# A change to a kernel

A Trainium2 kernel in raw Bass. Each change is traced through the code before it is run; then its result is given, and at the end why.

## The inputs

From the reference program:

~~~python
kernel_name = 'mk_decoder_preln_d1_seqx_r8_e6a80b'
~~~

The reference program's inputs, by name, type and shape:

~~~text
x: float32 [8, 128, 256]
ctx_2048: float32 [8, 128, 256]
L0_attn_wq_codes: float32 [256, 2048]
L0_attn_wq_scales: float32 [8, 2048]
L0_attn_bq: float32 [2048]
L0_attn_wk_codes: float32 [256, 2048]
L0_attn_wk_scales: float32 [8, 2048]
L0_attn_bk: float32 [2048]
L0_attn_wv_codes: float32 [256, 2048]
L0_attn_wv_scales: float32 [8, 2048]
L0_attn_bv: float32 [2048]
L0_attn_wo_codes: float32 [2048, 256]
L0_attn_wo_scales: float32 [64, 256]
L0_attn_bo: float32 [256]
L0_xattn_time_decay: float32 [256]
L0_xattn_time_first: float32 [256]
L0_ffn_W1: float32 [7, 256, 256]
L0_ffn_Wg: float32 [7, 256, 256]
L0_ffn_W2: float32 [7, 256, 256]
L0_ffn_Ws1: float32 [256, 256]
L0_ffn_Wsg: float32 [256, 256]
L0_ffn_Ws2: float32 [256, 256]
L0_ffn_gate_w: float32 [256, 7]
L0_ffn_gate_b: float32 [7]
L0_ffn_biases: float32 [7]
~~~

## The kernel

This version passes the check below. Parts that the changes do not touch are left out, as marked.

~~~python
from contextlib import ExitStack
import concourse.bass as bass
from concourse import mybir
F32 = mybir.dt.float32
F32R = mybir.dt.float32r
ALU = mybir.AluOpType
ACT = mybir.ActivationFunctionType
AX = mybir.AxisListType
P = 128
NB, S, D = 8, 128, 256
HALF = 4
T = HALF * S
NH, DH = 16, 128
KT = D // P
NE, TOPK = 7, 3
EXP = NE + 1
BLK = 32
STEPS = 2 * NH
UNITS = 2 * EXP
PW = KT * 3 * 2 * DH
OW = 2 * D
HW = KT * 2 * D
SEG = S + 1
EPS = 1e-5
EMPTY = -1e38
RESET = -2e38
SCALE = float(DH) ** -0.5
C_BQ, C_BK, C_BV, C_DECAY, C_FIRST, C_GATE = 0, NH, 2 * NH, 3 * NH, 3 * NH + KT, 3 * NH + 2 * KT
C_ALL = C_GATE + KT * NE
R_BO, R_GB, R_BIAS = 0, D, D + NE
R_ALL = D + 2 * NE
PASSES = ((0, 0), (0, 1), (1, 0))
def need(eng, sem, count):
    if not (isinstance(count, int) and count <= 0):
        eng.wait_ge(sem, count)
def live(i, n):
    return not isinstance(i, int) or 0 <= i < n
STAGES = {
    "stats_a": (1, -3), "norm_a": (2, 0), "keys_T": (2, 0), "k_copy": (2, 1),
    "uk_add": (3, 1), "maxima": (5, 2), "decayed": (5, 2), "exponents": (5, 2), "exp_12": (6, 4),
    "exp_34": (7, 4), "values": (7, 4), "scans": (8, 6), "sums": (10, 8), "inverse_1": (11, 8),
    "inverse_2": (13, 9), "outputs_T": (14, 10), "add_y": (15, 11), "norm_b": (16, 13), "x3_T": (16, 13),
    "x3_copies": (17, 14), "gate_logits": (17, 14), "x3_split": (17, 14), "logits": (18, 15),
}
EARLY = ("stats_a", "norm_a", "keys_T", "k_copy")
ATTENTION_AT = {0: (36, 36), 1: (40, 44)}
EXPERTS_AT = {2: (4, 4), 3: (8, 16)}
GATE_PARTS = (2, 7, 6)
GATE_STEPS = sum(GATE_PARTS)
def beside(table, clock, stages, now):
    for pr, starts in table.items():
        for name, stage in stages.items():
            if STAGES[name][clock] + starts[name not in EARLY] == now:
                stage(pr)
def beside_attention(stages, m, s):
    beside(ATTENTION_AT, 0, stages, 2 * m + s)
def beside_experts(stages, u, s):
    beside(EXPERTS_AT, 1, stages, 4 * u + s)
def decoder_layer(nc, x_in, ctx_in, wqkv, sqkv, wo, so, wup, wdown, consts, rows, out):
    with ExitStack() as stack:
        def sb(name, shape, dt=F32):
            return stack.enter_context(nc.sbuf_tensor(name, shape, dt))
        def bank(name):
            return stack.enter_context(nc.psum_tensor(name, [P, 512], F32))
        def sem(name):
            return stack.enter_context(nc.semaphore(name))
        x = sb("x", [P, NB, D])
        ctxT = sb("ctxT", [P, KT, NB * S])
        cst = sb("cst", [P, C_ALL])
        row = sb("row", [P, R_ALL])
        ident = sb("ident", [P, P])
        xnT = [[sb(f"xnT{h}{s}", [P, KT, T], F32R) for s in "hl"] for h in range(2)]
        x3T = [[sb(f"x3T{h}{s}", [P, KT, T], F32R) for s in "hl"] for h in range(2)]
        w_st = [sb(f"w_st{i}", [P, PW]) for i in range(2)]
        s_st = [sb(f"s_st{i}", [P, PW]) for i in range(2)]
        wo_st = [sb(f"wo_st{i}", [P, OW]) for i in range(2)]
        so_st = [sb(f"so_st{i}", [P, OW]) for i in range(2)]
        w_s = [[sb(f"w_s{i}{s}", [P, PW], F32R) for s in "hl"] for i in range(2)]
        wo_s = [[sb(f"wo_s{i}{s}", [P, OW], F32R) for s in "hl"] for i in range(2)]
        q_s = [sb(f"q{s}", [P, T], F32R) for s in "hl"]
# ... lines 81 to 94 left out
        mhalf = sb("mhalf", [P, 2])
        segs = lambda name, n=1: sb(name, [P, n * KT * 2, SEG])
        decay, pp, ap, bp, vp = (segs(n) for n in ("decay", "pp", "ap", "bp", "vp"))
        kp = [segs(f"kp{i}") for i in range(2)]
        dd, ee = segs("dd", 4), segs("ee", 4)
        wneg = sb("wneg", [P, KT])
        uk, tq, num, den = (sb(n, [P, KT * 2, S]) for n in ("uk", "tq", "num", "den"))
# ... lines 102 to 115 left out
        first_in, first_mul, first_hi, first_lo = (
            [sem(f"first_{n}{c}") for c in "qkv"] for n in ("in", "mul", "hi", "lo"))
        cst_in, row_in, ctx_in_s = sem("cst_in"), sem("row_in"), sem("ctx_in")
        w_in = [sem(f"w_in{i}") for i in range(2)]
        wo_in = [sem(f"wo_in{i}") for i in range(2)]
        stored = sem("stored")
        w_mul, w_hi, w_lo, wo_mul, wo_hi, wo_lo = (sem(n) for n in (
            "w_mul", "w_hi", "w_lo", "wo_mul", "wo_hi", "wo_lo"))
        q_psum, k_psum, v_psum, s_psum, t_psum, o_psum, wo_psum = (sem(n) for n in (
            "q_psum", "k_psum", "v_psum", "s_psum", "t_psum", "o_psum", "wo_psum"))
        q_hi, k_hi, q_lo, k_lo, v_cp, e_done, pt_cp, o_hi, o_lo = (sem(n) for n in (
            "q_hi", "k_hi", "q_lo", "k_lo", "v_cp", "e_done", "pt_cp", "o_hi", "o_lo"))
        s_max, n_max, r_inv, p_norm, wo_add = (sem(n) for n in (
            "s_max", "n_max", "r_inv", "p_norm", "wo_add"))
        ln_st, ln_mv, ln_ve, ln_rs, ln_x = ([sem(f"{n}_{a}") for a in "ab"] for n in (
            "ln_st", "ln_mv", "ln_ve", "ln_rs", "ln_x"))
        ln_T = sem("ln_T")
        xn_hi, xn_lo, x_bo = sem("xn_hi"), sem("xn_lo"), sem("x_bo")
        idn, consts_done, pads, wneg_s, dec_s = (sem(n) for n in (
            "idn", "consts_done", "pads", "wneg", "dec"))
        k_cp, uk_cp, p_scan, t_cp, q_max, d12_sub, d34_sub, e12_exp, e34_exp, v_mul, a_scan, b_scan = (sem(n) for n in (
            "k_cp", "uk_cp", "p_scan", "t_cp", "q_max", "d12_sub", "d34_sub", "e12_exp", "e34_exp", "v_mul", "a_scan", "b_scan"))
        n1_s, n2_s, d1_s, num_s, den_s, rec_s, y_s, y_psum, x2_s = (sem(n) for n in (
# ... lines 139 to 144 left out
        def qkv(i, s, kt, mat, a, b):
            at = (mat * KT + kt) * 2 * DH
            return w_s[i][s][:, at + a:at + b]
        def by_block(scales):
            rows_, n = scales.shape
            return scales.rearrange("b (o n) -> b o n", o=1).broadcast_to([rows_, BLK, n])
        def matrix(t, mat):
            return t[:, mat * PW // 3:(mat + 1) * PW // 3]
        def up(i, s, kt, mat, mt):
            at = (kt * 2 + mat) * D + mt * P
            return w_s[i][s][:, at:at + P]
        def seg(t, i=0):
            return t[:, i * 2 * KT:(i + 1) * 2 * KT, 1:SEG]
        def before(t, i=0):
            return t[:, i * 2 * KT:(i + 1) * 2 * KT, 0:S]
        def flat(t, i=0):
            return t[:, i * 2 * KT:(i + 1) * 2 * KT, :].rearrange("p s t -> p (s t)")
        def b_bank(pr):
            return aux if pr < 2 else t_ps
        block = stack.enter_context(nc.Block())
        @block.sync
        def _(sp):
            def load_w(p, i, g):
                need(sp, w_lo, p - 2)
                sp.dma_start(w_st[i][:], wqkv[g]).then_inc(w_in[i], 16)
                sp.dma_start(s_st[i][:], by_block(sqkv[g])).then_inc(w_in[i], 16)
            def load_wo(p, i, g):
                need(sp, wo_lo, p - 1)
                sp.dma_start(wo_st[i][:], wo[g]).then_inc(wo_in[i], 16)
                sp.dma_start(so_st[i][:], by_block(so[g])).then_inc(wo_in[i], 16)
            def load_up(u, i, e):
                need(sp, w_lo, NH + u - 2)
                sp.dma_start(w_st[i][:, 0:HW], wup[e]).then_inc(w_in[i], 16)
            def load_down(u, i, e):
                need(sp, wo_lo, NH + u - 1)
                sp.dma_start(wo_st[i][:], wdown[e]).then_inc(wo_in[i], 16)
            sp.dma_start(x[:, 0:2, :], x_in[:, 0:2, :]).then_inc(x_in_s[0], 16)
            for mat in range(3):
                sp.dma_start(matrix(w_st[0], mat), matrix(wqkv[0], mat)).then_inc(first_in[mat], 16)
            load_wo(0, 0, 0)
            load_w(1, 1, 1)
# ... lines 186 to 188 left out
            for h in range(2):
                def two_pairs(t):
                    for k in range(2):
                        load_w(8 * h + 2 * t + 2 + k, k, 2 * t + 2 + k)
                        load_wo(8 * h + 2 * t + 1 + k, (1 + k) % 2, 2 * t + 1 + k)
# ... lines 194 to 196 left out
                if h == 0:
                    sp.dma_start(ctxT[:], ctx_in).then_inc(ctx_in_s, 16)
                    load_w(8, 0, 0)
                    load_wo(7, 1, 7)
# ... lines 201 to 226 left out
        def _(pool):
            def mul_w(p, i, it):
                need(pool, w_in[i], 32 * (it + i))
                pool.tensor_tensor(w_st[i][:], w_st[i][:], s_st[i][:], ALU.mult).then_inc(w_mul, 1)
            def lo_w(p, i, n=PW):
                need(pool, w_hi, p)
                pool.tensor_tensor(w_s[i][1][:, 0:n], w_st[i][:, 0:n], w_s[i][0][:, 0:n].bitcast(F32),
                                   ALU.subtract).then_inc(w_lo, 1)
            def mul_wo(p, i, it):
                need(pool, wo_in[i], 32 * (it + 1))
                pool.tensor_tensor(wo_st[i][:], wo_st[i][:], so_st[i][:], ALU.mult).then_inc(wo_mul, 1)
            def lo_wo(p, i):
                need(pool, wo_hi, p + 1)
                pool.tensor_tensor(wo_s[i][1][:], wo_st[i][:], wo_s[i][0][:].bitcast(F32),
                                   ALU.subtract).then_inc(wo_lo, 1)
            def rstd_of(a, k):
                need(pool, ln_ve[a], k + 1)
                need(pool, ln_x[a], k)
                pool.tensor_tensor(rstd[a][:], veps[a][:], mhalf[:], ALU.pow).then_inc(ln_rs[a], 1)
            def add_bo(pr, b):
                need(pool, ln_x[0], pr + 1)
                if pr == 0:
                    pool.wait_ge(row_in, 16)
                bo = row[:, R_BO:R_BO + D].rearrange("p (o d) -> p o d", o=1).broadcast_to([P, 2, D])
                pool.tensor_tensor(x[:, b:b + 2, :], x[:, b:b + 2, :], bo, ALU.add).then_inc(x_bo, 1)
            def exponents(pr):
                need(pool, q_max, pr + 1)
                need(pool, t_cp, pr + 1)
                need(pool, e34_exp, pr)
                pool.tensor_tensor(seg(dd, 2), seg(dd, 2), seg(pp), ALU.subtract)
                pool.tensor_tensor(seg(dd, 3), seg(kp[pr % 2]), seg(pp), ALU.subtract).then_inc(d34_sub, 1)
            def values(pr):
                b = 2 * pr
                if pr == 0:
                    pool.wait_ge(ctx_in_s, 16)
                need(pool, e34_exp, pr + 1)
                for ct in range(KT):
                    v = ctxT[:, ct, b * S:(b + 2) * S].rearrange("p (b t) -> p b t", b=2)
                    i = pool.tensor_tensor(vp[:, 2 * ct:2 * ct + 2, 1:SEG],
                                           ee[:, 6 * KT + 2 * ct:6 * KT + 2 * ct + 2, 1:SEG], v, ALU.mult)
                i.then_inc(v_mul, 1)
                need(pool, y_psum, pr)
                for ct in range(KT):
                    v = ctxT[:, ct, b * S:(b + 2) * S].rearrange("p (b t) -> p b t", b=2)
                    i = pool.tensor_tensor(num[:, 2 * ct:2 * ct + 2, :],
                                           ee[:, 2 * KT + 2 * ct:2 * KT + 2 * ct + 2, 1:SEG], v, ALU.mult)
                i.then_inc(n2_s, 1)
                need(pool, a_scan, pr + 1)
                pool.tensor_tensor(uk[:], seg(ee, 0), before(ap), ALU.mult).then_inc(n1_s, 1)
                need(pool, b_scan, pr + 1)
                need(pool, rec_s, 2 * pr)
                pool.tensor_tensor(den[:], seg(ee, 0), before(bp), ALU.mult).then_inc(d1_s, 1)
            def lo_x3(pr):
                h, c = pr // 2, 2 * S * (pr % 2)
                need(pool, x3_hi, pr + 1)
                pool.tensor_tensor(x3T[h][1][:, :, c:c + 2 * S], x3f[:],
                                   x3T[h][0][:, :, c:c + 2 * S].bitcast(F32),
                                   ALU.subtract).then_inc(x3_lo, 1)
            pool.memset(mhalf[:], -0.5).then_inc(idn, 1)
            pool.memset(ident[:], 0.0).then_inc(idn, 1)
            pool.memset(tri[:], 1.0).then_inc(idn, 1)
            pool.wait_ge(idn, 3)
            pool.affine_select(out=ident[:], in_=ident[:], compare_op=ALU.not_equal, fill=1.0, base=0,
                               pattern=[[-1, P]], channel_multiplier=1).then_inc(idn, 1)
            pool.affine_select(out=tri[:], in_=tri[:], compare_op=ALU.is_gt, fill=0.0, base=0,
                               pattern=[[1, NE], [-1, NE]], channel_multiplier=0).then_inc(idn, 1)
            rstd_of(0, 0)
            rstd_of(0, 1)
            pool.wait_ge(first_in[2], 32)
            v0 = matrix(w_st[0], 2)
            pool.tensor_tensor(v0, v0, matrix(s_st[0], 2), ALU.mult).then_inc(first_mul[2], 1)
            pool.wait_ge(first_hi[2], 1)
            pool.tensor_tensor(matrix(w_s[0][1], 2), v0, matrix(w_s[0][0], 2).bitcast(F32),
                               ALU.subtract).then_inc(first_lo[2], 1)
            mul_wo(0, 0, 0)
            mul_w(1, 1, 0)
            def turn(it, sides=None):
                for k in range(2):
                    p = 2 * it + 1 + k
                    lo_w(p, (1 + k) % 2, HW if isinstance(p, int) and p == NH else PW)
                    if sides:
                        sides(4 * it + 2 * k, 0)
                    if live(p + 1, NH):
                        mul_w(p + 1, k % 2, it + 1)
                    if sides:
                        sides(4 * it + 2 * k, 1)
                    lo_wo(p - 1, k)
                    if sides:
                        sides(4 * it + 2 * k + 1, 0)
                    if live(p, NH):
                        mul_wo(p, (1 + k) % 2, it + k)
                    if sides:
                        sides(4 * it + 2 * k + 1, 1)
            def first_norms(m, s):
                if m < 2 and s == 1:
                    add_bo(m, 2 * m)
                elif (m, s) == (1, 0):
                    rstd_of(0, 2)
                elif (m, s) == (2, 1):
                    rstd_of(0, 3)
            def half_1_bias(m, s):
                if m in (NH, NH + 1) and s == 1:
                    add_bo(2 + m - NH, HALF + 2 * (m - NH))
            stages = {
                "stats_a": lambda pr: rstd_of(0, 4 + pr), "exponents": exponents, "values": values,
                "add_y": lambda pr: rstd_of(1, pr), "x3_split": lo_x3,
            }
            turn(0, first_norms)
            with pool.Fori(1, 4) as it:
                turn(it)
            for t in range(4, 8):
                turn(t, lambda m, s: (half_1_bias(m, s), beside_attention(stages, m, s)))
            def unit(u, k, sides=None):
                if live(u + 1, UNITS):
                    lo_w(NH + u + 1, (k + 1) % 2, HW)
                if sides:
                    sides(u, 0)
                lo_wo(NH + u, k)
                if sides:
                    for s in range(1, 4):
                        sides(u, s)
            for u in range(EXP):
                unit(u, u % 2, lambda u, s: beside_experts(stages, u, s))
            unit(8, 0)
            unit(9, 1)
# ... lines 352 to 357 left out
        def _(act):
            def ln1_hi(pr, h, hp_):
                need(act, ln_T, pr + 1)
                act.copy(xnT[h][0][:, :, 2 * S * hp_:2 * S * (hp_ + 1)],
                         aux[:].rearrange("p (k t) -> p k t", k=KT)).then_inc(xn_hi, 1)
            def softmax_exp(n):
                need(act, n_max, n + 1)
                need(act, p_norm, n)
                for b in range(HALF):
                    i = act.activation(e_sb[:, b, :], s_ps[:, b * S:(b + 1) * S], ACT.Exp, bias=nmx[:, b:b + 1],
                                       scale=SCALE, accum_out=rsum[:, b:b + 1])
                i.then_inc(e_done, 1)
            def hi_of(n, ps, dst, bias, ready, done, used):
                need(act, ready, n + 1)
                need(act, used, n)
                act.activation(dst, ps[:], ACT.Identity, bias=bias).then_inc(done, 1)
            def hi_w(p, i, n=PW):
                act.copy(w_s[i][0][:, 0:n], w_st[i][:, 0:n]).then_inc(w_hi, 1)
            def hi_w_start(i):
                act.copy(w_s[i][0][:, 0:PW // 2], w_st[i][:, 0:PW // 2])
            def hi_w_end(i):
                act.copy(w_s[i][0][:, PW // 2:PW], w_st[i][:, PW // 2:PW]).then_inc(w_hi, 1)
            def hi_wo(p, i):
                act.copy(wo_s[i][0][:], wo_st[i][:]).then_inc(wo_hi, 1)
            def k_copy(pr):
                need(act, ln_T, 4 + pr + 1)
                need(act, d34_sub, pr - 1)
                act.copy(seg(kp[pr % 2]), aux[:].rearrange("p (s t) -> p s t", t=S)).then_inc(k_cp, 1)
            def uk_add(pr):
                act.wait_ge(k_cp, pr + 1)
                need(act, num_s, pr)
                for ct in range(KT):
                    i = act.activation(uk[:, 2 * ct:2 * ct + 2, :], kp[pr % 2][:, 2 * ct:2 * ct + 2, 1:SEG],
                                       ACT.Identity, bias=cst[:, C_FIRST + ct:C_FIRST + ct + 1])
                i.then_inc(uk_cp, 1)
            def decayed(pr):
                need(act, p_scan, pr + 1)
                if pr == 0:
                    act.wait_ge(dec_s, 1)
                need(act, e34_exp, pr)
                for ct in range(KT):
                    at = 4 * KT + 2 * ct
                    i = act.activation(dd[:, at:at + 2, 1:SEG], pp[:, 2 * ct:2 * ct + 2, 0:S],
                                       ACT.Identity, bias=wneg[:, ct:ct + 1])
                i.then_inc(t_cp, 1)
            def exp_12(pr):
                need(act, d12_sub, pr + 1)
                need(act, den_s, pr)
                act.activation(ee[:, 0:4 * KT, 1:SEG], dd[:, 0:4 * KT, 1:SEG], ACT.Exp).then_inc(e12_exp, 1)
            def exp_34(pr):
                need(act, d34_sub, pr + 1)
                need(act, b_scan, pr)
                act.activation(ee[:, 4 * KT:, 1:SEG], dd[:, 4 * KT:, 1:SEG], ACT.Exp).then_inc(e34_exp, 1)
            def x3_copies(pr):
                h, c = pr // 2, 2 * S * (pr % 2)
                need(act, x3_psum, pr + 1)
                need(act, x3_lo, pr)
                act.copy(x3f[:], b_bank(pr)[:].rearrange("p (k t) -> p k t", k=KT)).then_inc(x3_cp, 1)
                act.wait_ge(x3_cp, pr + 1)
                act.copy(x3T[h][0][:, :, c:c + 2 * S], x3f[:]).then_inc(x3_hi, 1)
            for mat in range(3):
                act.dma_start(matrix(s_st[0], mat), by_block(matrix(sqkv[0], mat))).then_inc(first_in[mat], 16)
# ... lines 420 to 423 left out
            for mat in range(3):
                act.wait_ge(first_mul[mat], 1)
                act.copy(matrix(w_s[0][0], mat), matrix(w_st[0], mat)).then_inc(first_hi[mat], 1)
                if mat < 2:
                    ln1_hi(mat, 0, mat)
            act.wait_ge(cst_in, 16)
            act.activation(wneg[:], cst[:, C_DECAY:C_DECAY + KT], ACT.Exp).then_inc(wneg_s, 1)
            def step(it, j, half, sides=None):
                m = 4 * it + j
                head = lambda i: i % NH if isinstance(i, int) else i - NH * half
                if live(m - 1, STEPS):
                    softmax_exp(m - 1)
                if live(m - 2, STEPS):
                    n = m - 2
                    hi_of(n, o_ps, o_s[0][:, (j - 2) % 4, :], cst[:, bass.ds(C_BV + head(n), 1)],
                          o_psum, o_hi, o_lo)
                if live(m, STEPS):
                    hi_of(m, q_ps, q_s[0][:], cst[:, bass.ds(C_BQ + head(m), 1)], q_psum, q_hi, q_lo)
                    hi_of(m, k_ps, k_s[0][:], cst[:, bass.ds(C_BK + head(m), 1)], k_psum, k_hi, k_lo)
                    need(act, v_psum, m + 1)
                    b = 2 * (j % 2)
                    act.copy(v_sb[j // 2 % 2][:, b:b + 2, :],
                             v_ps[:].rearrange("p (b f) -> p b f", b=2)).then_inc(v_cp, 1)
                if sides:
                    sides(0)
                if live(m - 1, STEPS):
                    need(act, t_psum, m)
                    act.copy(pT[:], t_ps[:].rearrange("p (b f) -> p b f", b=HALF)).then_inc(pt_cp, 1)
                if live(m, STEPS):
                    if j % 2:
                        p = 2 * it + (j + 3) // 2
                        if live(p, NH):
                            need(act, w_mul, p)
                            hi_w_start((j + 3) // 2 % 2)
                    else:
                        p = 2 * it + j // 2
                        need(act, wo_mul, p + 1)
                        need(act, wo_psum, 2 * p - 2)
                        hi_wo(p, j // 2 % 2)
                        if live(p + 1, NH):
                            if isinstance(m, int) and m == 0:
                                act.wait_ge(w_mul, 1)
                                hi_w_start(1)
                            hi_w_end((j // 2 + 1) % 2)
                if sides:
                    sides(1)
            def turn(it, half, sides=None):
                for j in range(4):
                    step(it, j, half, (lambda s: sides(j, s)) if sides else None)
            def first_norms(j, s):
                if s == 0 and j >= 2:
                    ln1_hi(j, 1, j - 2)
            stages = {"k_copy": k_copy, "uk_add": uk_add, "decayed": decayed, "exp_12": exp_12, "exp_34": exp_34,
                      "x3_copies": x3_copies}
            turn(0, 0, first_norms)
            with act.Fori(1, 4) as it:
                turn(it, 0)
            def loaded(t, i):
                return 32 * (NH // 2 - 1 + i) + 16 * (t + 1)
            for m in range(NH, STEPS + 2):
                if m == STEPS - 2:
                    act.wait_ge(v_psum, STEPS - 2)
                    act.wait_ge(w_in[0], loaded(0, 0))
                    hi_w(NH, 0, HW)
                step(m // 4, m % 4, 1, lambda s: beside_attention(stages, m, s))
                if m == STEPS:
                    act.wait_ge(v_psum, STEPS)
                    act.wait_ge(w_in[1], loaded(0, 1))
                    hi_w(NH + 1, 1, HW)
            def gate_exp(h):
                act.wait_ge(g_step, GATE_STEPS * h + GATE_PARTS[0])
                act.activation(gp[:], g1[:], ACT.Exp).then_inc(g_exp, 1)
            def unit(t, k, sides=None):
                u, n = 2 * t + k, (k + 1) % 2
                if live(u + 1, UNITS) and not (isinstance(u, int) and u == 0):
                    act.wait_ge(w_in[n], loaded(t + k, n))
                    need(act, hg_psum, 2 * u)
                    hi_w(NH + u + 1, n, HW)
                act.wait_ge(wo_in[k], loaded(t, 1))
                if isinstance(u, int) and u < 2:
                    act.wait_ge(wo_psum, STEPS - 2 + 2 * u)
                need(act, y2_psum, 2 * u - 2)
# ... lines 506 to 508 left out
                for mt in range(2):
# ... lines 510 to 512 left out
                    act.activation(th[:, mt, :], h1_ps[mt][:], ACT.Tanh, scale=0.5).then_inc(th_s, 1)
                    if sides and mt == 0:
                        sides(1)
                    need(act, h_s, r + 1)
                    if isinstance(u, int) and u < 2:
                        act.wait_ge(wo_psum, STEPS)
                    act.copy(o_s[0][:, 2 * k + mt, :], hp[:, mt, :]).then_inc(h_hi, 1)
                    if sides:
                        sides(2 + mt)
            def gate_or_beside(u, s):
                if u % EXP == 0 and s == 1:
                    gate_exp(u // EXP)
                if u < EXP:
                    beside_experts(stages, u, s)
            for u in range(EXP + 2):
                unit(u // 2, u % 2, lambda s: gate_or_beside(u, s))
            with act.Fori(5, 7) as t:
                for k in range(2):
# ... lines 531 to 534 left out
        def _(dve):
            sub, mult, add = ALU.subtract, ALU.mult, ALU.add
            def stats(a, k, b):
                need(dve, ln_mv[a], k)
# ... lines 539 to 547 left out
                need(dve, ln_rs[a], k)
                dve.tensor_scalar(veps[a][:], mv[a][:, :, 1], EPS, None, add).then_inc(ln_ve[a], 1)
            def normalised(a, k, b):
                need(dve, ln_rs[a], k + 1)
                need(dve, x3_psum if a else ln_T, k)
                for i in range(2):
                    s = dve.tensor_scalar(lnx[a][:, i, :], x[:, b + i, :], mv[a][:, i, 0:1],
                                          rstd[a][:, i:i + 1], sub, mult)
                s.then_inc(ln_x[a], 1)
            def ln1_lo(pr, h, hp_):
                need(dve, xn_hi, pr + 1)
                c = slice(2 * S * hp_, 2 * S * (hp_ + 1))
                dve.tensor_tensor(xnT[h][1][:, :, c], aux[:].rearrange("p (k t) -> p k t", k=KT),
                                  xnT[h][0][:, :, c].bitcast(F32), sub).then_inc(xn_lo, 1)
            def add_out(w, j, half):
                need(dve, wo_psum, w + 1)
                if isinstance(w, int):
                    half = w // NH
                    if w < 2:
                        dve.wait_ge(x_bo, w + 1)
                    elif NH <= w < NH + 2:
                        dve.wait_ge(x_bo, w - NH + 3)
                need(dve, wo_add, w)
                b = HALF * half + 2 * (j % 2)
                xb = x[:, b:b + 2, :]
                dve.tensor_tensor(xb, w_ps[:].rearrange("p (b d) -> p b d", b=2), xb, add).then_inc(wo_add, 1)
            def softmax_max(n):
                need(dve, s_psum, n + 1)
                need(dve, n_max, n)
                dve.tensor_reduce(mx[:], s_ps[:].rearrange("p (b k) -> p b k", b=HALF), AX.X,
                                  ALU.max).then_inc(s_max, 1)
                dve.wait_ge(s_max, n + 1)
                need(dve, e_done, n)
                dve.tensor_scalar(nmx[:], mx[:], -SCALE, None, mult).then_inc(n_max, 1)
            def softmax_norm(n):
                need(dve, e_done, n + 1)
                need(dve, p_norm, n)
                dve.reciprocal(rinv[:], rsum[:]).then_inc(r_inv, 1)
                dve.wait_ge(r_inv, n + 1)
                need(dve, t_psum, n)
                ri = rinv[:].rearrange("p (b o) -> p b o", o=1).broadcast_to([P, HALF, S])
                dve.tensor_tensor(pn[:], e_sb[:], ri, mult).then_inc(p_norm, 1)
            def lo_of(n, ps, hi, lo, bias, ready, done):
                need(dve, ready, n + 1)
                dve.scalar_tensor_tensor(lo, ps[:], bias, hi.bitcast(F32), add, sub).then_inc(done, 1)
            def maxima(pr):
                need(dve, uk_cp, pr + 1)
                if pr == 0:
                    dve.wait_ge(pads, 1)
                dve.tensor_tensor_scan(flat(pp), flat(decay), flat(kp[pr % 2]), 0.0, add, ALU.max).then_inc(p_scan, 1)
                dve.wait_ge(p_scan, pr + 1)
                need(dve, n1_s, pr)
                dve.tensor_tensor(seg(ap), before(pp), uk[:], ALU.max).then_inc(q_max, 1)
                dve.wait_ge(q_max, pr + 1)
                need(dve, e12_exp, pr)
                dve.tensor_tensor(seg(dd, 0), before(pp), seg(ap), sub)
                dve.tensor_tensor(seg(dd, 1), uk[:], seg(ap), sub).then_inc(d12_sub, 1)
            def scans(pr):
                need(dve, v_mul, pr + 1)
                dve.tensor_tensor_scan(flat(ap), flat(ee, 2), flat(vp), 0.0, mult, add).then_inc(a_scan, 1)
                dve.tensor_tensor_scan(flat(bp), flat(ee, 2), flat(ee, 3), 0.0, mult, add).then_inc(b_scan, 1)
            def sums(pr):
                need(dve, n1_s, pr + 1)
                dve.tensor_tensor(num[:], num[:], uk[:], add).then_inc(num_s, 1)
                need(dve, d1_s, pr + 1)
                dve.tensor_tensor(den[:], den[:], seg(ee, 1), add).then_inc(den_s, 1)
            def inverse_1(pr):
                dve.wait_ge(den_s, pr + 1)
                dve.reciprocal(tq[:, 0:2, :], den[:, 0:2, :]).then_inc(rec_s, 1)
            def inverse_2(pr):
                dve.reciprocal(tq[:, 2:4, :], den[:, 2:4, :]).then_inc(rec_s, 1)
                dve.wait_ge(rec_s, 2 * pr + 2)
                dve.tensor_tensor(num[:], num[:], tq[:], mult).then_inc(y_s, 1)
            def add_y(pr):
                b = 2 * pr
                need(dve, y_psum, pr + 1)
                for i in range(2):
                    s = dve.tensor_tensor(x[:, b + i, :], b_bank(pr)[:, D * i:D * (i + 1)], x[:, b + i, :], add)
                s.then_inc(x2_s, 1)
                dve.wait_ge(x2_s, pr + 1)
                stats(1, pr, b)
            def logits(pr):
                b = 2 * pr
                need(dve, lg_psum, pr + 1)
                for i in range(2):
                    s = dve.tensor_tensor(lg[:, b + i, :], b_bank(pr)[:, NE * i:NE * (i + 1)], row[:, R_GB:R_GB + NE],
                                          add)
                s.then_inc(lg_s, 1)
            def first_mul_of(mat):
                dve.wait_ge(first_in[mat], 32)
                w0 = matrix(w_st[0], mat)
                dve.tensor_tensor(w0, w0, matrix(s_st[0], mat), mult).then_inc(first_mul[mat], 1)
            def first_lo_of(mat):
                dve.wait_ge(first_hi[mat], 1)
                dve.tensor_tensor(matrix(w_s[0][1], mat), matrix(w_st[0], mat),
                                  matrix(w_s[0][0], mat).bitcast(F32), sub).then_inc(first_lo[mat], 1)
            dve.wait_ge(x_in_s[0], 16)
            stats(0, 0, 0)
# ... lines 646 to 655 left out
            def recurrence_constants():
                for t, v in ((kp[0], EMPTY), (kp[1], EMPTY), (vp, 0.0), (ee, 0.0)):
                    dve.memset(t[:, :, 0], v).then_inc(consts_done, 1)
                dve.memset(we[:], 1.0).then_inc(consts_done, 1)
                dve.memset(decay[:], 0.0).then_inc(consts_done, 1)
                dve.wait_ge(wneg_s, 1)
                dve.tensor_scalar(wneg[:], wneg[:], -1.0, None, mult).then_inc(dec_s, 1)
                dve.wait_ge(dec_s, 1)
                dve.wait_ge(consts_done, 6)
                for ct in range(KT):
                    c = decay[:, 2 * ct:2 * ct + 2, 1:SEG]
                    dve.tensor_scalar(c, c, wneg[:, ct:ct + 1], None, add)
                dve.memset(decay[:, :, 0], RESET).then_inc(pads, 1)
            def step(it, j, half, sides=None):
                m = 4 * it + j
                head = lambda i: i % NH if isinstance(i, int) else i - NH * half
                if live(m - 1, STEPS):
                    softmax_max(m - 1)
                if live(m - 4, STEPS):
                    add_out(m - 4, j, half)
                if live(m - 1, STEPS):
                    softmax_norm(m - 1)
                if sides:
                    sides(m, 0)
                if live(m - 2, STEPS):
                    n, i = m - 2, (j - 2) % 4
                    lo_of(n, o_ps, o_s[0][:, i, :], o_s[1][:, i, :], cst[:, bass.ds(C_BV + head(n), 1)],
                          o_hi, o_lo)
                if live(m, STEPS):
                    lo_of(m, q_ps, q_s[0][:], q_s[1][:], cst[:, bass.ds(C_BQ + head(m), 1)], q_hi, q_lo)
                    lo_of(m, k_ps, k_s[0][:], k_s[1][:], cst[:, bass.ds(C_BK + head(m), 1)], k_hi, k_lo)
                if sides:
                    sides(m, 1)
            def first_norms(j, s):
                if (j, s) == (1, 0):
                    dve.wait_ge(x_in_s[2], 16)
                    stats(0, 2, HALF)
                elif s == 0 and j >= 2:
                    normalised(0, j, HALF + 2 * (j - 2))
                elif s == 1 and j >= 2:
                    if j == 2:
                        stats(0, 3, HALF + 2)
                    ln1_lo(j, 1, j - 2)
            def stats_a(pr):
                dve.wait_ge(wo_add, NH * (pr // 2 + 1) - 1 + pr % 2)
                stats(0, 4 + pr, 2 * pr)
            stages = {
                "stats_a": stats_a, "norm_a": lambda pr: normalised(0, 4 + pr, 2 * pr), "maxima": maxima,
                "scans": scans, "sums": sums, "inverse_1": inverse_1, "inverse_2": inverse_2, "add_y": add_y,
                "norm_b": lambda pr: normalised(1, pr, 2 * pr), "logits": logits,
            }
            for j in range(4):
                step(0, j, 0, first_norms)
            with dve.Fori(1, 4) as it:
                for j in range(4):
                    step(it, j, 0)
            for m in range(NH, STEPS + 4):
                step(m // 4, m % 4, 1, lambda m, s: beside_attention(stages, m, s))
                if m == NH:
                    recurrence_constants()
            def gate(h, part):
                c = slice(HALF * h, HALF * (h + 1))
                cast = lambda t: t.rearrange("p (b o) -> p b o", o=1).broadcast_to([P, HALF, NE])
                count = [GATE_STEPS * h + sum(GATE_PARTS[:part])]
                def then(i):
                    count[0] += 1
                    i.then_inc(g_step, 1)
                    dve.wait_ge(g_step, count[0])
                if part == 0:
                    dve.wait_ge(lg_s, 2 * (h + 1))
                    then(dve.tensor_reduce(gs[:], lg[:, c, :], AX.X, ALU.max))
                    then(dve.tensor_tensor(g1[:], lg[:, c, :], cast(gs[:]), sub))
                elif part == 1:
                    dve.wait_ge(g_exp, h + 1)
                    then(dve.tensor_reduce(gs[:], gp[:], AX.X, add))
                    then(dve.reciprocal(gr[:], gs[:]))
                    then(dve.tensor_tensor(g2[:], gp[:], cast(gr[:]), mult))
                    bias = row[:, R_BIAS:R_BIAS + NE].rearrange("p (o e) -> p o e", o=1).broadcast_to([P, HALF, NE])
                    then(dve.tensor_tensor(gb[:], g2[:], bias, add))
# ... lines 735 to 738 left out
                    then(dve.tensor_tensor(r2[:], other, own, ALU.is_equal))
                    then(dve.tensor_tensor(r2[:], r2[:], before_, mult))
                else:
                    then(dve.tensor_tensor(r1[:], r1[:], r2[:], add))
                    then(dve.tensor_reduce(g1[:], r1[:], AX.X, add))
                    then(dve.scalar_tensor_tensor(g1[:], g1[:], float(TOPK), g2[:], ALU.is_lt, mult))
                    then(dve.tensor_reduce(gs[:], g1[:], AX.X, add))
                    then(dve.reciprocal(gr[:], gs[:]))
                    dve.wait_ge(consts_done, 6)
                    then(dve.tensor_tensor(we[:, c, 0:NE], g1[:], cast(gr[:]), mult))
            def add_expert(u, half):
                for bb in range(2):
                    need(dve, y2_psum, 2 * u + bb + 1)
                    need(dve, acc, 2 * u + bb - 1)
                    for i in range(2):
                        b = HALF * half + 2 * bb + i
                        e = u - EXP * half
                        s = dve.scalar_tensor_tensor(x[:, b, :], y_ps[bb][:, D * i:D * (i + 1)],
                                                     we[:, b, bass.ds(e, 1)], x[:, b, :], mult, add)
                    s.then_inc(acc, 1)
            def lo_h(u, k):
                for mt in range(2):
                    need(dve, h_hi, 2 * u + mt + 1)
                    dve.tensor_tensor(o_s[1][:, 2 * k + mt, :], hp[:, mt, :],
                                      o_s[0][:, 2 * k + mt, :].bitcast(F32), sub).then_inc(h_lo, 1)
            def unit(t, k, half, sides=None):
                u = 2 * t + k
                if live(u - 1, UNITS):
                    lo_h(u - 1, (k + 1) % 2)
                if sides:
                    sides(u, 0)
                if live(u - 2, UNITS):
                    add_expert(u - 2, (u - 2) // EXP if isinstance(u, int) else half)
                if sides:
                    sides(u, 1)
                for mt in range(2):
                    r = 2 * u + mt
                    need(dve, th_s, r + 1)
                    dve.scalar_tensor_tensor(th[:, mt, :], th[:, mt, :], 1.0, h1_ps[mt][:], add,
                                             mult).then_inc(a_s, 1)
                    dve.wait_ge(a_s, r + 1)
                    need(dve, hg_psum, r + 1)
                    need(dve, h_lo, r - 1)
                    dve.scalar_tensor_tensor(hp[:, mt, :], th[:, mt, :], 0.5, hg_ps[mt][:], mult,
                                             mult).then_inc(h_s, 1)
                    if sides:
                        sides(u, 2 + mt)
            def gate_or_beside(u, s):
                if u % EXP == 0 and s != 1:
                    gate(u // EXP, (0, None, 1, 2)[s])
                if u < EXP:
                    beside_experts(stages, u, s)
# ... lines 791 to 802 left out
            def split_mm(out_, pairs):
                every = [(l[a], r[b]) for l, r in pairs for a, b in PASSES]
                for i, (l, r) in enumerate(every):
                    mm = pe.matmul(out_, l, r, start=i == 0, stop=i == len(every) - 1)
                return mm
            def ln_transpose(a, k, bank_):
                need(pe, ln_x[a], k + 1)
                for kt in range(KT):
                    for b in range(2):
                        at = (2 * kt + b) * S
                        mm = pe.transpose(bank_[:, at:at + S], lnx[a][:, b, kt * P:(kt + 1) * P], ident[:])
                return mm
            def ln1_T(pr):
                need(pe, xn_lo, pr)
                ln_transpose(0, pr, aux).then_inc(ln_T, 1)
            def scores(n):
                need(pe, q_lo, n + 1)
                need(pe, k_lo, n + 1)
                need(pe, e_done, n)
                for b in range(HALF):
                    c = slice(b * S, (b + 1) * S)
                    mm = split_mm(s_ps[:, c], [([t[:, c] for t in q_s], [t[:, c] for t in k_s])])
                mm.then_inc(s_psum, 1)
            def attend(n, j, vcount):
                need(pe, pt_cp, n + 1)
                need(pe, v_cp, vcount)
                need(pe, o_lo, n)
                i, f = j // 2, (j % 2) * DH
                for b in range(HALF):
                    mm = pe.matmul(o_ps[:, b * S:(b + 1) * S], v_sb[i][:, b, f:f + DH], pT[:, b, :],
                                   start=True, stop=True)
                mm.then_inc(o_psum, 1)
# ... lines 835 to 855 left out
            def prob_T(n):
                need(pe, p_norm, n + 1)
                need(pe, pt_cp, n)
                for b in range(HALF):
                    mm = pe.transpose(t_ps[:, b * S:(b + 1) * S], pn[:, b, :], ident[:])
                mm.then_inc(t_psum, 1)
            def project_out(w, j, pair):
                need(pe, o_lo, 2 * pair + 2)
                need(pe, wo_lo, pair + 1)
                need(pe, wo_add, w)
                i = j // 2
                for b in range(2):
                    t = (2 * (j % 2) + b) * S
                    mm = split_mm(w_ps[:, D * b:D * (b + 1)],
                                  [([o_s[s][:, 2 * i + h, t:t + S] for s in range(2)],
                                    [wo_s[i][s][:, D * h:D * (h + 1)] for s in range(2)]) for h in range(2)])
                mm.then_inc(wo_psum, 1)
            def step(it, j, half, sides=None, filler=None):
                m = 4 * it + j
                if live(m - 1, STEPS):
                    scores(m - 1)
                if filler and not live(m - 1, STEPS):
                    filler()
                if live(m - 2, STEPS):
                    attend(m - 2, (j - 2) % 4, 4 * it + 2 * ((j - 2) // 2) + 2)
                if filler and live(m - 1, STEPS):
                    filler()
                if live(m, STEPS):
                    project(m, j, half, 2 * it + j // 2)
                if sides:
                    sides(m, 0)
                if live(m - 1, STEPS):
                    prob_T(m - 1)
                if live(m - 3, STEPS):
                    project_out(m - 3, (j - 3) % 4, 2 * it + (j - 3) // 2)
                if sides:
                    sides(m, 1)
            def first_norms(j, s):
                if s == 0 and j >= 2:
                    ln1_T(j)
            def keys_T(pr):
                need(pe, xn_lo, 4)
                need(pe, k_cp, pr)
                if pr == 2:
                    pe.wait_ge(lg_s, 2)
                ln_transpose(0, 4 + pr, aux).then_inc(ln_T, 1)
# ... lines 902 to 915 left out
            def x3_T(pr):
                need(pe, x2_s, pr + 1)
                ln_transpose(1, pr, b_bank(pr)).then_inc(x3_psum, 1)
            def gate_logits(pr):
                need(pe, x3_cp, pr + 1)
                for b in range(2):
                    for kt in range(KT):
                        at = C_GATE + NE * kt
                        mm = pe.matmul(b_bank(pr)[:, NE * b:NE * (b + 1)], x3f[:, kt, b * S:(b + 1) * S],
                                       cst[:, at:at + NE], start=kt == 0, stop=kt == KT - 1)
                mm.then_inc(lg_psum, 1)
# ... lines 927 to 936 left out
            def up_projection(u, k, half, mt):
                need(pe, w_lo, NH + u)
                need(pe, x3_lo, 2 * (half + 1))
                xs = x3T[half]
                if isinstance(u, int) and u == 0:
                    for used in ((q_lo, k_lo), (v_cp, e_done))[mt]:
                        pe.wait_ge(used, STEPS)
                need(pe, h_s, 2 * u + mt - 1)
                for mat, ps, ready in ((0, h1_ps, h1_psum), (1, hg_ps, hg_psum)):
                    split_mm(ps[mt][:], [([up(k, s, kt, mat, mt) for s in range(2)],
                                          [xs[s][:, kt, :] for s in range(2)])
                                         for kt in range(KT)]).then_inc(ready, 1)
# ... lines 949 to 984 left out
def kernel(**inputs):
# ... lines 986 to 991 left out
    def by_pair(mats, rows, tiles):
        t = np.stack(mats).reshape(len(mats), tiles, rows, pairs, 2 * DH)
        return np.ascontiguousarray(t.transpose(3, 2, 0, 1, 4)).reshape(pairs, rows, -1)
    def over_block(s):
        return s
# ... lines 997 to 1017 left out
    t = {k: nc.dram_tensor(k, v.shape, mb.dt.from_np(v.dtype), kind="ExternalInput").ap()
         for k, v in arrays.items()}
    out = nc.dram_tensor("out", (S, NB, D), mb.dt.from_np(arrays["x_in"].dtype), kind="ExternalOutput").ap()
# ... lines 1021 to 1025 left out
~~~

## The check

Each version is built for the chip and then run in the instruction-level simulator with its race detector on. The run must end, and the outputs must be finite and agree with the reference within bounds. A version can fail by a data race, a semaphore race, a deadlock, NaN or inf, wrong values, a read of memory that it has not written, or a refusal by the build. The simulator fills memory that was never written with NaN and refuses most reads of bytes that still belong to an earlier tile.

## Change 1, to the kernel above

~~~diff
--- before.py
+++ after.py
@@ -38,7 +38,8 @@
 STAGES = {
     "stats_a": (1, -3), "norm_a": (2, 0), "keys_T": (2, 0), "k_copy": (2, 1),
     "uk_add": (3, 1), "maxima": (5, 2), "decayed": (5, 2), "exponents": (5, 2), "exp_12": (6, 4),
-    "exp_34": (7, 4), "values": (7, 4), "scans": (8, 6), "sums": (10, 8), "inverse_1": (11, 8),
+    "exp_34": (7, 4), "value_products": (7, 4), "scans": (9, 6), "state_products": (9, 6), "sums": (10, 8),
+    "inverse_1": (11, 8),
     "inverse_2": (13, 9), "outputs_T": (14, 10), "add_y": (15, 11), "norm_b": (16, 13), "x3_T": (16, 13),
     "x3_copies": (17, 14), "gate_logits": (17, 14), "x3_split": (17, 14), "logits": (18, 15),
 }
@@ -255,22 +256,18 @@
                 need(pool, e34_exp, pr)
                 pool.tensor_tensor(seg(dd, 2), seg(dd, 2), seg(pp), ALU.subtract)
                 pool.tensor_tensor(seg(dd, 3), seg(kp[pr % 2]), seg(pp), ALU.subtract).then_inc(d34_sub, 1)
-            def values(pr):
+            def value_products(pr):
                 b = 2 * pr
                 if pr == 0:
                     pool.wait_ge(ctx_in_s, 16)
-                need(pool, e34_exp, pr + 1)
-                for ct in range(KT):
-                    v = ctxT[:, ct, b * S:(b + 2) * S].rearrange("p (b t) -> p b t", b=2)
-                    i = pool.tensor_tensor(vp[:, 2 * ct:2 * ct + 2, 1:SEG],
-                                           ee[:, 6 * KT + 2 * ct:6 * KT + 2 * ct + 2, 1:SEG], v, ALU.mult)
-                i.then_inc(v_mul, 1)
+                need(pool, e12_exp, pr + 1)
                 need(pool, y_psum, pr)
                 for ct in range(KT):
                     v = ctxT[:, ct, b * S:(b + 2) * S].rearrange("p (b t) -> p b t", b=2)
                     i = pool.tensor_tensor(num[:, 2 * ct:2 * ct + 2, :],
                                            ee[:, 2 * KT + 2 * ct:2 * KT + 2 * ct + 2, 1:SEG], v, ALU.mult)
                 i.then_inc(n2_s, 1)
+            def state_products(pr):
                 need(pool, a_scan, pr + 1)
                 pool.tensor_tensor(uk[:], seg(ee, 0), before(ap), ALU.mult).then_inc(n1_s, 1)
                 need(pool, b_scan, pr + 1)
@@ -300,35 +297,40 @@
                                ALU.subtract).then_inc(first_lo[2], 1)
             mul_wo(0, 0, 0)
             mul_w(1, 1, 0)
+            def wo_splits(p, k, it):
+                lo_wo(p - 1, k)
+                if live(p, NH):
+                    mul_wo(p, (1 + k) % 2, it + k)
             def turn(it, sides=None):
                 for k in range(2):
                     p = 2 * it + 1 + k
                     lo_w(p, (1 + k) % 2, HW if isinstance(p, int) and p == NH else PW)
+                    wo_first = not (isinstance(p, int) and p == 1)
+                    if wo_first:
+                        wo_splits(p, k, it)
                     if sides:
                         sides(4 * it + 2 * k, 0)
+                        sides(4 * it + 2 * k, 1)
                     if live(p + 1, NH):
                         mul_w(p + 1, k % 2, it + 1)
-                    if sides:
-                        sides(4 * it + 2 * k, 1)
-                    lo_wo(p - 1, k)
+                    if not wo_first:
+                        wo_splits(p, k, it)
                     if sides:
                         sides(4 * it + 2 * k + 1, 0)
-                    if live(p, NH):
-                        mul_wo(p, (1 + k) % 2, it + k)
-                    if sides:
                         sides(4 * it + 2 * k + 1, 1)
             def first_norms(m, s):
-                if m < 2 and s == 1:
-                    add_bo(m, 2 * m)
-                elif (m, s) == (1, 0):
+                if (m, s) == (1, 0):
                     rstd_of(0, 2)
                 elif (m, s) == (2, 1):
                     rstd_of(0, 3)
+                elif s == 1 and m % 2:
+                    add_bo(m // 2, 2 * (m // 2))
             def half_1_bias(m, s):
                 if m in (NH, NH + 1) and s == 1:
                     add_bo(2 + m - NH, HALF + 2 * (m - NH))
             stages = {
-                "stats_a": lambda pr: rstd_of(0, 4 + pr), "exponents": exponents, "values": values,
+                "stats_a": lambda pr: rstd_of(0, 4 + pr), "exponents": exponents, "value_products": value_products,
+                "state_products": state_products,
                 "add_y": lambda pr: rstd_of(1, pr), "x3_split": lo_x3,
             }
             turn(0, first_norms)
@@ -373,10 +375,6 @@
                 act.activation(dst, ps[:], ACT.Identity, bias=bias).then_inc(done, 1)
             def hi_w(p, i, n=PW):
                 act.copy(w_s[i][0][:, 0:n], w_st[i][:, 0:n]).then_inc(w_hi, 1)
-            def hi_w_start(i):
-                act.copy(w_s[i][0][:, 0:PW // 2], w_st[i][:, 0:PW // 2])
-            def hi_w_end(i):
-                act.copy(w_s[i][0][:, PW // 2:PW], w_st[i][:, PW // 2:PW]).then_inc(w_hi, 1)
             def hi_wo(p, i):
                 act.copy(wo_s[i][0][:], wo_st[i][:]).then_inc(wo_hi, 1)
             def k_copy(pr):
@@ -454,17 +452,15 @@
                         p = 2 * it + (j + 3) // 2
                         if live(p, NH):
                             need(act, w_mul, p)
-                            hi_w_start((j + 3) // 2 % 2)
+                            hi_w(p, (j + 3) // 2 % 2)
                     else:
                         p = 2 * it + j // 2
                         need(act, wo_mul, p + 1)
                         need(act, wo_psum, 2 * p - 2)
                         hi_wo(p, j // 2 % 2)
-                        if live(p + 1, NH):
-                            if isinstance(m, int) and m == 0:
-                                act.wait_ge(w_mul, 1)
-                                hi_w_start(1)
-                            hi_w_end((j // 2 + 1) % 2)
+                        if isinstance(m, int) and m == 0:
+                            act.wait_ge(w_mul, 1)
+                            hi_w(1, 1)
                 if sides:
                     sides(1)
             def turn(it, half, sides=None):
@@ -563,9 +559,7 @@
                 need(dve, wo_psum, w + 1)
                 if isinstance(w, int):
                     half = w // NH
-                    if w < 2:
-                        dve.wait_ge(x_bo, w + 1)
-                    elif NH <= w < NH + 2:
+                    if NH <= w < NH + 2:
                         dve.wait_ge(x_bo, w - NH + 3)
                 need(dve, wo_add, w)
                 b = HALF * half + 2 * (j % 2)
@@ -603,11 +597,20 @@
                 dve.tensor_tensor(seg(dd, 0), before(pp), seg(ap), sub)
                 dve.tensor_tensor(seg(dd, 1), uk[:], seg(ap), sub).then_inc(d12_sub, 1)
             def scans(pr):
+                if pr == 0:
+                    dve.wait_ge(ctx_in_s, 16)
+                need(dve, e34_exp, pr + 1)
+                for ct in range(KT):
+                    v = ctxT[:, ct, 2 * pr * S:2 * (pr + 1) * S].rearrange("p (b t) -> p b t", b=2)
+                    i = dve.tensor_tensor(vp[:, 2 * ct:2 * ct + 2, 1:SEG],
+                                          ee[:, 6 * KT + 2 * ct:6 * KT + 2 * ct + 2, 1:SEG], v, mult)
+                i.then_inc(v_mul, 1)
                 need(dve, v_mul, pr + 1)
                 dve.tensor_tensor_scan(flat(ap), flat(ee, 2), flat(vp), 0.0, mult, add).then_inc(a_scan, 1)
                 dve.tensor_tensor_scan(flat(bp), flat(ee, 2), flat(ee, 3), 0.0, mult, add).then_inc(b_scan, 1)
             def sums(pr):
                 need(dve, n1_s, pr + 1)
+                need(dve, n2_s, pr + 1)
                 dve.tensor_tensor(num[:], num[:], uk[:], add).then_inc(num_s, 1)
                 need(dve, d1_s, pr + 1)
                 dve.tensor_tensor(den[:], den[:], seg(ee, 1), add).then_inc(den_s, 1)
@@ -706,6 +709,7 @@
             }
             for j in range(4):
                 step(0, j, 0, first_norms)
+            dve.wait_ge(x_bo, 2)
             with dve.Fori(1, 4) as it:
                 for j in range(4):
                     step(it, j, 0)
~~~

### Trace

1. Hunks in order.
   - STAGES: "values" becomes "value_products" (7, 4); "scans" moves from 8 to 9 on clock 0; "state_products" (9, 6) is new.
   - Pool `values` is split. The `vp` product leaves Pool, `value_products` writes `num` after `e12_exp`, and `state_products` holds the `uk` and `den` products.
   - Pool `turn`: `wo_splits` (lo_wo, mul_wo) runs directly after `lo_w`, except for p == 1. Both sides of an even m precede `mul_w`. `add_bo(0)` and `add_bo(1)` move to m = 1 and m = 3. The stage dict is renamed.
   - ACT: `hi_w_start`/`hi_w_end` become one `hi_w` at odd j; at m == 0 it is `hi_w(1, 1)`.
   - DVE `add_out`: the `w < 2` wait on `x_bo` is removed, and `dve.wait_ge(x_bo, 2)` comes before the Fori.
   - DVE `scans` writes `vp` and increments `v_mul`; `sums` also waits `n2_s`.

2. Names. Every key in the Pool and DVE dicts exists in the new STAGES, and "values" is used nowhere else that is printed. The `vp` operands are SBUF F32 of [P, 2, 128], all starting at partition 0, so they are legal on DVE and raise no different-quadrant question.

3. Does the single `hi_w` overwrite weights PE still reads? PW = 1536; q is 0–511, k is 512–1023, v is 1024–1535. The old start copy wrote 0–767 at odd j; now k's upper half and v are written there too. At m = 1, ACT has already passed `q_psum` and `k_psum` 2 (inside `hi_of`) and `need(act, v_psum, m + 1)` = 2. v_sb is filled by halves, `b = 2 * (j % 2)`, so odd j is the pair's second v half. The body of `project` is partly left out, but the unchanged `act.wait_ge(v_psum, STEPS - 2)` before a write to 0:HW (1024 columns) uses the same reading of these counts. All three matrices are finished for that slot.

4. `w_hi` counts: m = 0 gives hi_w(1); m = 1 gives p = 0+2 = 2, slot 0; m = 3 gives p = 3, slot 1; m = 27 gives p = 15; m = 29 gives p = 16, not live. That is 15 increments, and hi_w(NH) makes 16, as `lo_w(p)` expects. Each of the 15 copies inside `step` waits `w_mul` >= p, or 1 at m = 0.

5. Does the new Pool order deadlock with ACT? The Pool chain is mul_wo(0), mul_w(1), lo_w(1), mul_w(2), lo_wo(0), mul_wo(1), lo_w(2), lo_wo(1), mul_wo(2), mul_w(3).
   - ACT at m = 0 needs wo_mul 1 and w_mul 1; m = 1 needs w_mul 2; m = 2 needs wo_mul 2 and gives wo_hi 2; m = 3 needs w_mul 3.
   - lo_wo(1) needs wo_hi 2, from m = 2, before w_mul 3 is asked for. With p = 1 the old order is kept, and ACT reaches w_mul 2 at m = 1 with no need of wo_hi 2.
   - Middle trip, p = 3: lo_w(3) takes w_hi 3 from m = 3. lo_wo(2) takes wo_hi 3 from m = 4, whose wo_mul 3 is already there and whose wo_psum 2 comes from PE step 4. Then mul_w(4) serves m = 5.
   - SP: load_w(p+1) wants w_lo p-1 and load_wo(p) wants wo_lo p-1. Both are given before mul_wo(p).
   - Last trip, p = 16: lo_w(16) takes hi_w(NH) at m = 30 and lo_wo(15) takes wo_hi 16 from step 30. Neither mul is live.

6. Prologue norms. `rstd_of(0, 3)` at (2, 1) now follows lo_wo(1), so it follows ACT step 2. Does ACT step 2 need DVE's normalised(0, 3)? It needs n_max 2, t_psum 2 and ln_T 3; the last comes from normalised(0, 2) via `rstd_of(0, 2)` at (1, 0). Only step 3 needs rstd 3. No cycle.

7. `x_bo`. add_bo(0) runs at (1, 1) and add_bo(1) at (3, 1). For m = 0..3, `live(m - 4, STEPS)` is false, so the first add_out is in the Fori, where w is not an int; the removed `w < 2` branch was therefore never taken. The new wait for 2 precedes every add_out of that loop. Does Pool reach count 2 without DVE step 4? It needs mul_w(3) (w_in[1] at 64, w_lo 1), ln_ve 4 from DVE (2, 1), and ln_x 2. All are earlier. For w = 16, 17 the waits of 3 and 4 remain.

8. Pool sides at even m now follow ACT's hi_wo of step m, and ACT's hi_w at m+1 waits for them through mul_w. A pool side at (m, 1) may therefore use ACT up to (m, 1) and DVE up to (m+1, 1).
   - (18, 1), rstd 4: DVE stats_a at (18, 1), where wo_add is 15. Reached.
   - (20, 1), exponents(0): DVE maxima and ACT decayed, both (20, 1). Reached. rstd 5 uses DVE (20, 1).
   - (22, 1), state_products(0): a_scan from DVE (22, 1), which needs e34_exp from ACT (21, 1), which needs d34_sub from Pool (20, 1). Reached.
   - (24, 1), exponents(1): same form as pair 0. (26, 1): x3_split(0) uses ACT (26, 1), and state_products(1) uses DVE (26, 1). (30, 1): x3_split(1) uses ACT (30, 1).
   - In reverse, ACT's hi_wo at m needs DVE and PE only up to points before their (m, 1) sides; none waits on Pool (m, 1). DVE sums at (23, 0) waits on Pool (22, 1), which does not need it.

9. Data of the split. `value_products(0)` runs at (21, 1). exp_12 at (21, 0) covers ee columns 0:4*KT, and the product reads 2*KT..4*KT, so `e12_exp` is the right count. `num` reuse for pair 1 at (25, 1) waits y_psum 1 from PE (25, 0), after inverse_2(0).
   - `sums` waits n1_s and n2_s, so both Pool writes are in.
   - The next exp_12 waits den_s, which follows n2_s, n1_s and d1_s: no `ee` read is open.

10. `vp` on DVE. It waits e34_exp and, at pr 0, ctx_in_s; it then waits its own v_mul before the scan. That wait matters: the Trainium skill's VectorE page says the pipeline drain does not make a same-engine read-after-write safe. For reuse, n1_s >= pr+1 in `sums` follows a_scan, so the old scan has finished reading.
   - exp_34(pr+1) rewrites ee groups 2 and 3 after b_scan, itself after v_mul. Closed.
   - `ap` is overwritten after e34_exp, later on ACT than exp_12, which waited d12_sub.
   - state_products writes `uk` after a_scan, past the maxima reads; `den` waits rec_s, and `bp` reads are closed by d1_s in `sums`.

11. v_mul now has one incrementer, DVE, and one waiter. x_bo and n2_s keep one incrementer each. No mixed counts.

12. Expert clock, pair 2: exp_12, exp_34 and value_products at 8 = (2, 0); scans and state_products at 10 = (2, 2); sums at 12 = (3, 0). Pool's lo_wo(18) sits between the two parts, so it no longer waits on DVE (2, 2). value_products(2) needs y_psum 2, from pair 1. Pair 3: products at 20 = (5, 0) need y_psum 3 from outputs_T(2) at 14; scans at 22, sums at 24. Lines of ACT's `unit` are left out; the printed dependences all point backwards.

13. The mathematics is unchanged: the same products and sums, on another engine for `vp`. No buffer is added. The riskiest new accesses are the full hi copy over v weights, closed by `need(act, v_psum, m + 1)`, and DVE's write of `vp`, closed by `need(dve, v_mul, pr + 1)` and n1_s. No fault was found; what remains is the left-out part of `project`. The forecast is a pass.

Verdict before the run: it passes the check (chance of passing: 87 in 100).

### Result

The version passed the check.

## Why change 1 passed

A near version failed with a data race:

~~~text
RaceCondition: Single-core race (core 0)
READ(x) without proper synchronization with prior op WRITE(x) which is Pool instruction #28, but this READ is only synchronized with Pool instructions through #27.
Prior Instruction I-382 :  PL TensorTensor wait:S[ln_x_a]>=2 out=[dt.float32@x_set+512:[[2048, 128], [1, 512]]] in=[dt.float32@x_set+512:[[2048, 128], [1, 512]], dt.float32@row_set:[[270, 128], [0, 2], [1, 256]]] op=AluOpType.add  update:S[x_bo]++1
[cut]
~~~

From that version to this one:

~~~diff
--- before.py
+++ after.py
@@ -560,7 +560,5 @@
                 if isinstance(w, int):
                     half = w // NH
-                    if w < 2:
-                        dve.wait_ge(x_bo, w + 1)
-                    elif NH <= w < NH + 2:
+                    if NH <= w < NH + 2:
                         dve.wait_ge(x_bo, w - NH + 3)
                 need(dve, wo_add, w)
@@ -712,4 +710,5 @@
             for j in range(4):
                 step(0, j, 0, first_norms)
+            dve.wait_ge(x_bo, 2)
             with dve.Fori(1, 4) as it:
                 for j in range(4):
~~~

The most breakable place is `x`. The change moves `add_bo(1)` from side (1, 1) to side (3, 1), making it the last Pool instruction of `turn(0, first_norms)`. In the kernel before, `rstd_of(0, 3)` at (2, 1) was issued after it, and DVE's `normalised(0, 3, ...)` waits `ln_rs[0]` for 4, so DVE was ordered behind the bias add before its first `add_out`. Now `rstd_of(0, 3)` comes before `add_bo(1)` and gives no such cover.

The old `if w < 2` wait did not help either. Steps 0 to 3 call no `add_out`, because `live(m - 4, STEPS)` is false, and inside the Fori `w` is not an int, so that wait was never emitted.

The near version keeps this dead branch and lacks `dve.wait_ge(x_bo, 2)`. Its message names the Pool add on `x_set+512`, 512 elements long, waiting `ln_x_a` for 2: that is `add_bo(1, 2)`. The reader, synchronized through #27 only, is likely DVE's `add_out` for w = 1; the message does not print it. #27 is likely `mul_w(3)`, issued just before. The passing version waits for both `x_bo` increments ahead of the Fori, so each `add_out` follows both adds. The deciding rule comes from the code and the message.

On a chip. No chip run of this version is shown, and a pass in the simulator leaves that open.

The trace in hindsight. The forecast was right. Step 7 decided it: it found that the `w < 2` branch was never taken and that the new wait for 2 precedes every `add_out` of the loop. It did not say that moving `add_bo(1)` behind `rstd_of(0, 3)` removes the old cover, and step 13 named the `hi_w` copy and `vp` as riskiest instead of `x`.

Step 3 rests partly on the left-out body of `project`, and step 12 on left-out lines of ACT's `unit`. The pass settles, for the simulator, the doubts on deadlock in the new Pool order, the full `hi_w` copy and the `vp` write on DVE.

To carry over. When an instruction moves later in its queue, check which later instruction's semaphore had ordered its readers, and whether a wait guarded by `isinstance(w, int)` is emitted at all once the call sits in a Fori.
